# A change to a kernel

A Trainium2 kernel in raw Bass. Each change is traced through the code before it is run; then its result is given, and at the end why.

## The inputs

The reference program's inputs, by name, type and shape:

~~~text
L0_attn_q: float32 [1, 2048, 128]
L0_attn_W_query: float32 [16, 128, 8]
L0_attn_W_key: float32 [16, 128, 8]
L0_attn_W_val: float32 [16, 128, 8]
L0_attn_W_out: float32 [16, 8, 128]
L0_ffn_slot_init: float32 [64, 128]
L0_ffn_slot_scale: float32 [64, 1]
L0_ffn_w1: float32 [64, 256]
L0_ffn_b1: float32 [64]
L0_ffn_w2: float32 [64, 64]
L0_ffn_b2: float32 [64]
L0_ffn_gru_wih: float32 [384, 128]
L0_ffn_gru_whh: float32 [384, 128]
L0_ffn_gru_bih: float32 [384]
L0_ffn_gru_bhh: float32 [384]
L0_ffn_wv: float32 [128, 128]
L0_ffn_bv: float32 [128]
L0_ffn_wo: float32 [128, 128]
L0_ffn_bo: float32 [128]
L0_ffn_tau: float32 [1]
L0_c: float32 [1, 128]
L0_wmod: float32 [128, 768]
L1_attn_Wq: float32 [128, 128]
L1_attn_Wk: float32 [128, 128]
L1_attn_Wv: float32 [128, 128]
L1_attn_Wb: float32 [128]
L1_attn_ln_g: float32 [128]
L1_attn_ln_b: float32 [128]
L1_ffn_gate_w: float32 [64, 128]
L1_ffn_gate_b: float32 [64]
L1_ffn_expert_w: float32 [64, 128, 128]
L1_ffn_expert_b: float32 [64, 128]
L1_c: float32 [1, 128]
L1_wmod: float32 [128, 768]
L2_attn_Wr: float32 [128, 128]
L2_attn_Wk: float32 [128, 128]
L2_attn_Wv: float32 [128, 128]
L2_attn_Wo: float32 [128, 128]
L2_attn_W1: float32 [512, 128]
L2_attn_b1: float32 [512]
L2_attn_W2: float32 [128, 512]
L2_attn_b2: float32 [128]
L2_attn_ln1_g: float32 [128]
L2_attn_ln1_b: float32 [128]
L2_attn_ln2_g: float32 [128]
L2_attn_ln2_b: float32 [128]
L2_ffn_CB: float32 [128, 128]
L2_ffn_SCB: float32 [128]
L2_ffn_bias: float32 [128]
L2_c: float32 [1, 128]
L2_wmod: float32 [128, 768]
L3_attn_wq: float32 [128, 128]
L3_attn_wk: float32 [128, 128]
L3_attn_wv: float32 [128, 128]
L3_attn_wgq: float32 [128, 64]
L3_attn_wgk: float32 [128, 64]
L3_attn_wgv: float32 [128, 64]
L3_attn_r_out_w: float32 [64, 128]
L3_attn_gate_local_w: float32 [16, 8]
L3_attn_gate_remote_w: float32 [16, 8]
L3_attn_w_out: float32 [128, 128]
L3_ffn_centroids: float32 [8, 128]
L3_ffn_ln_g: float32 [128]
L3_ffn_ln_b: float32 [128]
L3_ffn_w1: float32 [8, 128, 512]
L3_ffn_b1: float32 [8, 512]
L3_ffn_w2: float32 [8, 512, 128]
L3_ffn_b2: float32 [8, 128]
L3_c: float32 [1, 128]
L3_wmod: float32 [128, 768]
~~~

## The kernel

This version passes the check below. Parts that the changes do not touch are left out, as marked.

~~~python
from contextlib import ExitStack
from itertools import accumulate
import numpy as np
import concourse.bass as bass
from concourse import mybir
F32 = mybir.dt.float32
BF16 = mybir.dt.bfloat16
I32 = mybir.dt.int32
U32 = mybir.dt.uint32
ALU = mybir.AluOpType
ACT = mybir.ActivationFunctionType
AX_X = mybir.AxisListType.X
P = 128
S = 2048
# ... lines 15 to 18 left out
SHIFT_A, SCALE_A, GATE_A, SHIFT_B, SCALE_B, GATE_B = range(6)
class Chain:
    def __init__(self, eng, sem):
        self.eng, self.sem, self.n = eng, sem, 0
# ... lines 23 to 38 left out
    def sb(self, name, shape, dt=F32):
        return self.ctx.enter_context(self.nc.sbuf_tensor(f"{self.name}_{name}", shape, dt))
    def ps(self, name, shape, dt=F32):
        return self.ctx.enter_context(self.nc.psum_tensor(f"{self.name}_{name}", shape, dt))
    def sem(self, name):
        return self.nc.alloc_semaphore(f"{self.name}_{name}")
# ... lines 45 to 56 left out
def bcast(ap, *shape):
    return ap.broadcast_to(list(shape))
# ... lines 59 to 70 left out
def mod_copies(act, g, layer, ps_cols, ps_rows, done):
    act.wait_ge(done, 1)
    at = 6 * layer
    for n, which, one in ((0, SHIFT_A, 0.0), (2, SCALE_A, 1.0)):
        act.activation(g.mod_cols[:, at + which:at + which + 4:3], ps_cols[:, n:n + 2], ACT.Identity, bias=one)
# ... lines 76 to 145 left out
        link = Chain(pool, self.step)
# ... lines 147 to 165 left out
def stage_norm_affine(nc, g, name, src, out, gain, add_of, next_mod=None):
    with Stage(nc, name) as st:
# ... lines 168 to 180 left out
        with st.block() as block:
# ... lines 182 to 193 left out
            def _(dve):
# ... lines 195 to 199 left out
                for t in range(NT + 2):
                    if t < NT:
                        step(dve.scalar_tensor_tensor(scaled[:, t % 3, :], src[:, t, :], mv[:, t, 0:1], gain,
                                                      ALU.subtract, ALU.mult))
# ... lines 204 to 208 left out
def stage_norm(nc, g, name, src, normed, turned=None, scale_col=None, shift_col=None, beside=None, next_mod=None,
               gating=None):
    with Stage(nc, name) as st:
# ... lines 212 to 227 left out
        with st.block() as block:
# ... lines 229 to 233 left out
            def _(dve):
                link = Chain(dve, chain)
                spread_of_tokens(dve, link, g, mv, var, std, rstd, corr, var_ready, std_ready)
                for t in range(NT):
                    dve.tensor_scalar(normed[:, t, :], src[:, t, :], mv[:, t, 0:1], rstd[:, t:t + 1],
                                      ALU.subtract, ALU.mult).then_inc(tile_normed, 1)
# ... lines 240 to 258 left out
            def _(act):
# ... lines 260 to 263 left out
                for j in range(NC4 if turned is not None else 0):
                    act.wait_ge(bank_full, j + 1)
                    act.activation(turned[:, c4(j)], ps[:, j, :], ACT.Identity, bias=shift_col, scale=scale_col)\
# ... lines 267 to 283 left out
GROUP = 4
# ... lines 285 to 295 left out
def rest_parts(link, eng, parts, rest, full, done):
    link(eng.tensor_tensor(rest, full, parts[0], ALU.subtract))
    link(eng.tensor_copy(parts[1], rest))
    eng.tensor_tensor(parts[2], rest, parts[1], ALU.subtract).then_inc(done, 1)
# ... lines 300 to 368 left out
def stage_l0_attend(nc, loads, g, V_aug, qp, kp, Q, K, ones_placed, O):
    LEAD = 4
    with Stage(nc, "l0att") as st:
        probs = st.sb("probs", [P, 2, NC4, BANK])
# ... lines 373 to 391 left out
        expd = st.sem("expd")
# ... lines 393 to 436 left out
        with st.block() as block:
# ... lines 438 to 466 left out
            def _(pe):
# ... lines 468 to 499 left out
                def values(h, kt, part):
# ... lines 501 to 503 left out
                    for c in range(NC4):
                        if part == 0:
                            pe.wait_ge(expd, (h * NT + kt) * NC4 + c + 1)
                        mm = pe.matmul(ps_v[32 * c:32 * c + 32, cols], V_aug[:, kt, h, :], probs[:, kt % 2, c, cols],
# ... lines 508 to 526 left out
                for h in range(L0_H):
                    pe.wait_ge(nm_placed[h % 2], 2 * 16 * (h // 2 + 1))
                    for kt in range(NT):
                        todo = list(plan[h, kt])
                        for pair in range(2):
                            n = (h * NT + kt) * NC4 + 2 * pair
                            if n >= 2:
                                pe.wait_ge(expd, n - 1)
# ... lines 535 to 549 left out
            def _(act):
# ... lines 551 to 557 left out
                for n in range(L0_H * NT * NC4):
# ... lines 559 to 564 left out
                    act.activation(probs[:, kt % 2, c, :], ps_s[:, n % 3, :], ACT.Exp).then_inc(expd, 1)
                copy_values(L0_H - 1)
            @block.vector
            def _(dve):
                link = Chain(dve, chain)
                def negate(h):
# ... lines 571 to 577 left out
                def normalise(h, src):
# ... lines 579 to 583 left out
                    dve.tensor_tensor(o, v[:, :, :, 0:L0_K], bcast(rden[:].unsqueeze(3), P, 4, NC4, L0_K),
                                      ALU.mult).then_inc(m_read, 1)
                for n in range(2 * NT):
                    dve.wait_ge(first_filled, 2 * (n + 1))
                    dve.tensor_reduce(half_negmax[:, 0, n // 2, n % 2:n % 2 + 1], first_scores[n % 4], AX_X, ALU.max,
                                      negate=True).then_inc(first_read, 1)
                for i, what in enumerate(turns):
                    if i in negate_before:
                        negate(negate_before[i])
# ... lines 593 to 595 left out
                    if what[0] == "max":
                        t, half = what[2:]
                        dve.tensor_reduce(half_negmax[:, h % 2, t, half:half + 1], src, AX_X, ALU.max,
                                          negate=True).then_inc(m_read, 1)
# ... lines 600 to 669 left out
SLOTS, TOPK, HID = 64, 8, 64
def stage_l0_route(nc, loads, g, alpha, alphaT, w):
    with Stage(nc, "l0route") as st:
# ... lines 673 to 683 left out
        top = st.sb("top", [P, NT, TOPK])
# ... lines 685 to 703 left out
        with st.block() as block:
# ... lines 705 to 725 left out
            def _(act):
                act.wait_ge(bias_ready, 1)
                for j in range(NC4):
                    act.wait_ge(hid_done, j + 1)
                    act.activation(hidT[0:HID, c4(j)], ps_h[:, j, :], ACT.Gelu, bias=bias1[:]).then_inc(hid_ready, 1)
                for t in range(NT):
                    if t == 0:
                        act.wait_ge(left_ready, 1)
                    act.activation(alpha[:, t, :], logits[:, t, :], ACT.Exp, bias=negtop[:, t:t + 1])\
# ... lines 735 to 743 left out
            def _(dve):
# ... lines 745 to 762 left out
                for t in range(NT):
                    link.mark(dve.max(top[:, t, :], logits[:, t, :]))
                link.wait()
                for t in range(NT):
                    link.mark(dve.match_replace(left[:, t, :], top[:, t, :], logits[:, t, :], -3e38))
                dve.tensor_scalar(negtop[:], top[:, :, 0], -1.0, None, ALU.mult).then_inc(left_ready, 1)
# ... lines 769 to 772 left out
                link(dve.tensor_reduce(total[:], alpha[:], AX_X, ALU.add))
                link(dve.reciprocal(total[:], total[:]))
                dve.tensor_tensor(alpha[:], alpha[:], bcast(total[:].unsqueeze(2), P, NT, SLOTS), ALU.mult)\
                   .then_inc(alpha_ready, 1)
def stage_l0_slots(nc, loads, g, alpha, alphaT, w):
    with Stage(nc, "l0slots") as st:
# ... lines 779 to 819 left out
        with st.block() as block:
# ... lines 821 to 867 left out
            def _(dve):
# ... lines 869 to 885 left out
                link(dve.tensor_tensor(hn[:], w.slots[:], n[:], ALU.subtract))
# ... lines 887 to 917 left out
def stage_l1_project(nc, loads, g, w):
    with Stage(nc, "l1proj") as st:
# ... lines 920 to 938 left out
        with st.block() as block:
# ... lines 940 to 970 left out
            def _(dve):
# ... lines 972 to 978 left out
                link(dve.tensor_reduce(ss[:], sq[:], AX_X, ALU.add))
# ... lines 980 to 982 left out
                link(dve.tensor_tensor(w.bv[:], w.bv[:], bcast(w.beta[:].unsqueeze(2), P, NT, P), ALU.mult))
# ... lines 984 to 989 left out
                dve.tensor_tensor(w.k[:], k_raw, bcast(norm[:].unsqueeze(2), P, NT, P), ALU.mult).then_inc(k_ready, 1)
                dve.wait_ge(k_ready, 1)
                dve.tensor_tensor(w.bk[:], w.k[:], bcast(w.beta[:].unsqueeze(2), P, NT, P), ALU.mult)
def stage_l1_chunks(nc, loads, g, w):
    with Stage(nc, "l1chunk") as st:
# ... lines 995 to 998 left out
        X = st.sb("X", [P, NT, P])
# ... lines 1000 to 1020 left out
        def mask(i, n):
            return bcast(masks[:, i:i + 1, :], P, n, P)
        with st.block() as block:
# ... lines 1024 to 1116 left out
            def _(dve):
                link = Chain(dve, chain)
                for j in range(NC4):
                    dve.wait_ge(g_done, j + 1)
                    src = (ps_y if j < 2 else ps_t)[:, j % 2, :].rearrange("p (t f) -> p t f", t=4)
                    dve.tensor_tensor(A[:, 4 * j:4 * j + 4, :], src, bcast(
                        w.beta[:, 4 * j:4 * j + 4].unsqueeze(2), P, 4, P), ALU.mult).then_inc(a_ready, 1)
# ... lines 1124 to 1129 left out
                for j in range(NC4):
                    dve.tensor_tensor(T[:, 4 * j:4 * j + 4, :], bcast(g.ident[:].unsqueeze(1), P, 4, P),
                                      C[:, 0, 4 * j:4 * j + 4, :], ALU.subtract).then_inc(t_init, 1)
                for n in range(NC4 * len(LEVELS)):
                    j, last = n % NC4, n >= NC4 * (len(LEVELS) - 1)
                    dve.wait_ge(tx_done, n + 1)
                    if not last:
                        dve.tensor_tensor(tiles(T, j), tiles(T, j), ps_t[:, n % 2, :], ALU.subtract)
                    dve.tensor_tensor(tiles(X, j), tiles(X, j), ps_x[:, n % 2, :], ALU.subtract)\
# ... lines 1139 to 1142 left out
def stage_l1_states(nc, loads, g, w, O):
    with Stage(nc, "l1state") as st:
# ... lines 1145 to 1156 left out
        with st.block() as block:
# ... lines 1158 to 1184 left out
            def _(dve):
                for c in range(NT):
# ... lines 1187 to 1190 left out
                    else:
                        dve.wait_ge(ws_done, c)
                        dve.tensor_tensor(V[:, c % 2, :], w.U[:, c, :], ps_v[:, c % 2, 0:P],
                                          ALU.subtract).then_inc(v_ready, 1)
# ... lines 1195 to 1202 left out
def gated_rows(pool, loads, gain, shift, g, gate_row, gated):
# ... lines 1204 to 1207 left out
    pool.tensor_tensor(g.x[:], g.x[:], bcast(shift[:].unsqueeze(1), P, NT, P), ALU.add).then_inc(gated, 1)
# ... lines 1209 to 1227 left out
EXPERTS = 64
# ... lines 1229 to 1231 left out
class Gating:
    def __init__(self, st, loads, idx):
        self.loads, self.idx = loads, idx
        self.logits = st.sb("logits", [P, NT, EXPERTS])
        self.top = st.sb("top", [P, NT, 8])
# ... lines 1237 to 1246 left out
    def choose(self, dve):
        link = Chain(dve, self.step)
        dve.wait_ge(self.loads.done, self.loads.all)
        bias = bcast(self.loads["l1_gate_b"][:].unsqueeze(1), P, 8, EXPERTS)
        for b in range(2):
            dve.wait_ge(self.logits_done, 2 * (b + 1))
            link(dve.tensor_tensor(self.logits[:, 8 * b:8 * b + 8, :],
                                   self.ps[:, b, :].rearrange("p (t s) -> p t s", t=8), bias, ALU.add))
            for t in range(8 * b, 8 * b + 8):
                link.mark(dve.max(self.top[:, t, :], self.logits[:, t, :]))
            link.wait()
            for t in range(8 * b, 8 * b + 8):
                link.mark(dve.max_index(self.idx[:, t, :], self.top[:, t, :], self.logits[:, t, :]))
def stage_l1_route(nc, loads, g, idx, slot, member, gang_expert):
    with Stage(nc, "l1route") as st:
# ... lines 1262 to 1285 left out
        with st.block() as block:
# ... lines 1287 to 1303 left out
            def _(dve):
# ... lines 1305 to 1307 left out
                dve.tensor_tensor(member[:], bcast(iota_row[:].unsqueeze(2), P, EXPERTS, NT),
                                  bcast(expert[:].unsqueeze(1), P, EXPERTS, NT), ALU.is_equal)\
# ... lines 1310 to 1320 left out
                link.mark(dve.tensor_tensor(first[:], gangs_upto[:], gangs[:], ALU.subtract))
                link(dve.tensor_scalar(ended[:], gangs_upto[:], iota[:], None, ALU.is_le))
                link(dve.tensor_reduce(gang_col[:], ended[:], AX_X, ALU.add))
# ... lines 1324 to 1327 left out
                link(dve.scalar_tensor_tensor(place[:], bcast(first[:].unsqueeze(2), P, EXPERTS, NT), float(GANG),
                                              place[:], ALU.mult, ALU.add))
                link(dve.tensor_tensor(own[:].rearrange("p t e -> p e t"), place[:], member[:], ALU.mult))
                link(dve.tensor_reduce(slot_f[:], own[:], AX_X, ALU.add))
# ... lines 1332 to 1334 left out
def stage_l1_experts(nc, d, g, loads, W, sorted_in, sorted_out, zeroed, weights_loaded, slot, member, gang_expert):
# ... lines 1336 to 1338 left out
    with Stage(nc, "l1exp") as st:
# ... lines 1340 to 1364 left out
        with st.block() as block:
# ... lines 1366 to 1434 left out
            def _(act):
# ... lines 1436 to 1439 left out
                for n in range(QUADS):
# ... lines 1441 to 1443 left out
                    act.activation(rowsT[:, n % 2, :], ps_t[:, n % 2, 0:2 * P], ACT.Identity,
                                   bias=mod_col(g, 1, SHIFT_B), scale=mod_col(g, 1, SCALE_B)).then_inc(rows_ready, 1)
            @block.vector
            def _(dve):
# ... lines 1448 to 1454 left out
                gates = bcast(gate[0:GANG, :].unsqueeze(1), GANG, 4, P)
# ... lines 1456 to 1466 left out
def layer1_experts(nc, d, g):
# ... lines 1468 to 1470 left out
    with Stage(nc, "l1ffn") as st:
# ... lines 1472 to 1481 left out
        for_bias = Loads(nc, d, st, "bias", "ident16", "l1_expert_b")
# ... lines 1483 to 1485 left out
        nc.sync.dma_start(sorted_in.rearrange("(p j k) f -> p j (k f)", p=P, k=ZEROS),
                          bcast(zeros[:].unsqueeze(1), P, rows, ZEROS * P)).then_inc(zeroed, 16)
# ... lines 1488 to 1513 left out
def lif(dve, name, X, U, groups, length, check, passes, m):
# ... lines 1515 to 1534 left out
    link = Chain(dve, m.step)
# ... lines 1536 to 1543 left out
    with dve.While(lambda: dve.snap(unsettled)):
        dve.sem_clear(m.step)
        link = Chain(dve, m.step)
# ... lines 1547 to 1551 left out
        link(dve.tensor_reduce(m.count[:, 0:1], differ, AX_X, ALU.add))
# ... lines 1553 to 1556 left out
        link(dve.tensor_reduce(m.differ[0:1, 0:1], m.count_turned[0:1, :], AX_X, ALU.add))
# ... lines 1558 to 1560 left out
def stage_l2_mix(nc, loads, g, h_tm, r):
    with Stage(nc, "l2mix") as st:
        w = loads["l2_wrkvo"]
        X = st.sb("X", [P, 3, S])
# ... lines 1565 to 1576 left out
        with st.block() as block:
# ... lines 1578 to 1598 left out
            def _(pool):
                pool.tensor_tensor(h_tm[:], g.xn[:], bcast(mod_row(g, 2, SCALE_A).unsqueeze(1), P, NT, P),
                                   ALU.mult).then_inc(h_scaled, 1)
                pool.wait_ge(h_scaled, 1)
                pool.tensor_tensor(h_tm[:], h_tm[:], bcast(mod_row(g, 2, SHIFT_A).unsqueeze(1), P, NT, P),
# ... lines 1604 to 1632 left out
def stage_l2_hidden(nc, loads, for_add, g, x1n, x1_tm, X):
    with Stage(nc, "l2hid") as st:
# ... lines 1635 to 1646 left out
        with st.block() as block:
# ... lines 1648 to 1656 left out
            def _(act):
# ... lines 1658 to 1660 left out
                for n in range(4 * NC4):
                    act.wait_ge(in_done, n + 1)
                    f = n // NC4
                    act.activation(tokens_of(X_steps, HIDDEN_LENGTH, f, n % NC4),
                                   by_chunk(ps[:, n % 8, :], HIDDEN_LENGTH), ACT.Identity, scale=0.5,
                                   bias=half_b[:, f:f + 1]).then_inc(in_copied, 1)
            @block.gpsimd
            def _(pool):
                pool.wait_ge(loads.done, loads.all)
                pool.tensor_tensor(x1_tm[:], x1n[:], bcast(gain[:].unsqueeze(1), P, NT, P), ALU.mult)\
                    .then_inc(x1_scaled, 1)
                pool.wait_ge(x1_scaled, 1)
                pool.tensor_tensor(x1_tm[:], x1_tm[:], bcast(shift[:].unsqueeze(1), P, NT, P), ALU.add)\
# ... lines 1674 to 1676 left out
def stage_l2_spikes(nc, loads, g, X, x1_tm):
    with Stage(nc, "l2spk") as st:
# ... lines 1679 to 1696 left out
        with st.block() as block:
# ... lines 1698 to 1712 left out
            def _(act):
                act.wait_ge(bias_ready, 1)
                act.wait_ge(h2_done, 1)
                for j in range(NC4):
                    act.activation(tokens_of(in_steps, OUT_LENGTH, 0, j), by_chunk(ps[:, j, :], OUT_LENGTH),
                                   ACT.Identity, scale=0.5, bias=half_b[:]).then_inc(h2_copied, 1)
# ... lines 1719 to 1741 left out
def layer2_spiking(nc, d, g):
    with Stage(nc, "l2") as st:
# ... lines 1744 to 1752 left out
        ln_cols = for_norm["l2_ln1cols"]
        nc.scalar.wait_ge(for_norm.done, for_norm.all)
        stage_l2_mix(nc, for_mix, g, h_tm, x1_tm)
        stage_norm(nc, g, "l2norm1", x1_tm, h_tm, g.hT, ln_cols[:, 0:1], ln_cols[:, 1:2])
        X = st.sb("X", [P, 4, S])
        stage_l2_hidden(nc, for_hidden, for_add, g, h_tm, x1_tm, X)
        stage_l2_spikes(nc, for_spikes, g, X, x1_tm)
        stage_norm_affine(nc, g, "l2norm2", x1_tm, g.x, for_add["l2_ln2g"][:], lambda t: g.x[:, t, :], next_mod=3)
def layer2_product(nc, d, g):
    with Stage(nc, "l2ffn") as st:
        loads = Loads(nc, d, st, "product", "l2_CBT", "l2_SCB", "l2_bias")
        adaln(nc, g, 2, SCALE_B, SHIFT_B)
        w = loads["l2_CBT"]
        scale = loads["l2_SCB"]
        bias = loads["l2_bias"]
        tmp = st.sb("tmp", [P, 2, 4, P])
        ps = st.ps("ps", [P, 4, BANK])
        rows_ready = st.sem("rows_ready")
        done = st.sem("done")
        shifted = st.sem("shifted")
        chain = st.sem("chain")
        with st.block() as block:
            @block.tensor
            def _(pe):
                pe.wait_ge(loads.done, loads.all)
                for t in range(NT):
                    mm = pe.matmul(ps[:, t // 4, c1(t % 4)], g.hT[:, c1(t)], w[:], start=True, stop=True)
                    if t % 4 == 3:
                        mm.then_inc(done, 1)
            @block.gpsimd
            def _(pool):
                pool.wait_ge(rows_ready, 1)
                pool.tensor_tensor(g.x[:], g.x[:], bcast(bias[:].unsqueeze(1), P, NT, P), ALU.add).then_inc(shifted, 1)
                pool.wait_ge(shifted, 1)
            @block.vector
            def _(dve):
                link = Chain(dve, chain)
                gate = mod_row(g, 2, GATE_B)
                dve.wait_ge(loads.done, loads.all)
                link(dve.tensor_scalar(scale[:], scale[:], 1.0 / 127.0, None, ALU.mult))
                link.mark(dve.tensor_tensor(scale[:], scale[:], gate, ALU.mult))
                dve.tensor_tensor(bias[:], bias[:], gate, ALU.mult).then_inc(rows_ready, 1)
                link.wait()
                for j in range(NC4):
                    dve.wait_ge(done, j + 1)
                    link(dve.tensor_tensor(tmp[:, j % 2], ps[:, j, :].rearrange("p (t f) -> p t f", t=4),
                                           bcast(scale[:].unsqueeze(1), P, 4, P), ALU.mult))
                    if j == 0:
                        dve.wait_ge(shifted, 1)
                    xs = g.x[:, 4 * j:4 * j + 4, :]
                    link(dve.tensor_tensor(xs, xs, tmp[:, j % 2], ALU.add))
                    tile_stats(dve, g, g.x, range(4 * j, 4 * j + 4))
WINDOW = 32
SPAN = P + WINDOW
L3_H, L3_K = 16, 8
LAT_H, LAT_K, LATENTS = 8, 8, 64
GROUP_BUFS = 3
BLOCKS = 8
MASK_ROWS = 2 * WINDOW + BLOCKS
L3_TERMS = MASK_ROWS + 6 * L3_K
L3_WITH_MAX = L3_TERMS + 3
def load_group(sp, Q, K, q_parts, k_parts, grp, loaded):
    for r in range(6):
        for operand, dram, part, at in ((Q, q_parts, SPLITS_Q[r], 0), (K, k_parts, SPLITS_K[r], WINDOW)):
            src = dram[part, GROUP * L3_K * grp:GROUP * L3_K * (grp + 1), :].rearrange("(h k) t -> k h t", k=L3_K)
            row = MASK_ROWS + r
            sp.dma_start(operand[grp % GROUP_BUFS][row:row + 6 * L3_K - 5:6, :, at:at + S], src)\
              .then_inc(loaded[grp % GROUP_BUFS], 16)
CONSTANT_ROWS = 16 * 3
def load_mask_rows(sp, d, Q, K, placed):
    for operand, name in ((Q, "local_mask_q"), (K, "local_mask_k")):
        sp.dma_start(operand[0][0:MASK_ROWS, 0, :], d[name]).then_inc(placed, 16)
def copy_mask_rows(copy, operand, buf, copied):
    heads = slice(1 if buf == 0 else 0, GROUP)
    n = heads.stop - heads.start
    copy(operand[buf][0:MASK_ROWS, heads, :],
         bcast(operand[0][0:MASK_ROWS, 0:1, :], MASK_ROWS, n, S + WINDOW)).then_inc(copied, 1)
def load_constant_rows(sp, d, Q, K, buf, placed):
    sp.dma_start(K[buf][L3_TERMS:L3_WITH_MAX], d["ones_l3"]).then_inc(placed, 16)
    sp.dma_start(K[buf][MASK_ROWS:L3_TERMS, :, 0:WINDOW], d["zeros_l3"][0:L3_TERMS - MASK_ROWS]).then_inc(placed, 16)
# ... lines 1833 to 1838 stand in the diff
        head_rows = loads["head_rows"]
        gate_w = loads["l3_gates"]
        gate_m = st.sb("gate_m", [P, 2, L3_H])
        causal = loads["lat_causal"]
        ident16 = loads["ident16"]
        gqT = st.sb("gqT", [LATENTS, S])
        pooled = st.sb("pooled", [P, LATENTS])
# ... lines 1846 to 1854 stand in the diff
        ps_a = st.ps("ps_a", [P, 4, BANK])
        ps_t = st.ps("ps_t", [P, 2, BANK])
        ps_r = st.ps("ps_r", [P, 2, BANK])
        gq_done = st.sem("gq_done")
        gq_copied = st.sem("gq_copied")
        pool_ready = st.sem("pool_ready")
        gkv_done = st.sem("gkv_done")
        gkv_ready = st.sem("gkv_ready")
        r_done = st.sem("r_done")
        r_copied = st.sem("r_copied")
        gm_ready = st.sem("gm_ready")
# ... lines 1866 to 1871 stand in the diff
        p_ready = st.sem("p_ready")
        turned = st.sem("turned")
        pt_copied = st.sem("pt_copied")
        rem_done = st.sem("rem_done")
        rem_copied = st.sem("rem_copied")
        chain = st.sem("chain")
        with st.block() as block:
            @block.sync
            def _(sp):
                sp.wait_ge(stored, 16 * 6)
                for grp in range(2):
                    load_group(sp, Q, K, q_parts, k_parts, grp, group_loaded)
            @block.tensor
            def _(pe):
                pe.wait_ge(loads.done, loads.all)
                for j in range(NC4):
                    pe.matmul(ps_a[0:LATENTS, j, :], wg[:, 0, :], g.hT[:, c4(j)], start=True, stop=True)\
                      .then_inc(gq_done, 1)
                pe.wait_ge(pool_ready, 1)
                for i in range(2):
                    mm = pe.matmul(ps_t[0:LATENTS, i, 0:LATENTS], wg[:, 1 + i, :], pooled[:], start=True, stop=True)
                mm.then_inc(gkv_done, 1)
                pe.wait_ge(gm_ready, 1)
                for t in range(NT):
                    mm = pe.matmul(ps_r[:, 0, 2 * L3_H * t:2 * L3_H * (t + 1)], q[:, c1(t)],
                                   gate_m[:].rearrange("p a h -> p (a h)"), start=True, stop=True)
                mm.then_inc(gates_done, 1)
                pe.wait_ge(gkv_ready, 2)
                for c in range(4):
                    mm = pe.matmul(ps_r[:, 1, c1(c)], gv[:, 2 * c:2 * c + 2, :].rearrange("p h n -> p (h n)"),
                                   r_out[:], start=True, stop=True)
                mm.then_inc(r_done, 1)
                def score(t):
# ... lines 1905 to 1911 stand in the diff
                              stop=True).then_inc(scored, 1)
                def turn(t):
                    pe.wait_ge(p_ready, t + 1)
                    if t == 0:
                        pe.wait_ge(gkv_ready, 2)
                    if t >= 2:
                        pe.wait_ge(pt_copied, t - 1)
                    p = probs[:, t % PROBS, :, :].rearrange("p h n -> p (h n)")
                    for c in range(4):
                        mm = pe.transpose(ps_t[:, t % 2, c1(c)], p[:, c1(c)], g.ident[:])
                    mm.then_inc(turned, 1)
                def values(t):
                    pe.wait_ge(pt_copied, t + 1)
                    if t < 2:
                        pe.wait_ge(r_copied, 1)
                        pe.wait_ge(gates_read, 1)
                    else:
                        pe.wait_ge(rem_copied, t - 1)
                    for c in range(4):
                        mm = pe.matmul(ps_r[:, t % 2, 0:P], PT[:, t % 2, c1(c)], R[:, c, :], start=(c == 0),
                                       stop=(c == 3))
                    mm.then_inc(rem_done, 1)
                score(0)
                score(1)
                for t in range(NT + 1):
                    if t + 2 < NT:
                        score(t + 2)
                    if t < NT:
                        turn(t)
                    if t >= 1:
                        values(t - 1)
            @block.scalar
            def _(act):
                for j in range(NC4):
                    act.wait_ge(gq_done, j + 1)
                    act.activation(gqT[:, c4(j)], ps_a[0:LATENTS, j, :], ACT.Identity, scale=LAT_K ** -0.5)\
                       .then_inc(gq_copied, 1)
                act.wait_ge(gates_done, 1)
                act.activation(gates[:].rearrange("p a t h -> p t a h"),
                               ps_r[:, 0, :].rearrange("p (t a h) -> p t a h", t=NT, a=2), ACT.Sigmoid,
                               scale=L3_K ** 0.5).then_inc(gates_read, 1)
                act.wait_ge(r_done, 1)
# ... lines 1954 to 1963 stand in the diff
                            act.wait_ge(rem_done, t - 2)
                        act.activation(PT[:, (t - 1) % 2, :], ps_t[:, (t - 1) % 2, :], ACT.Identity)\
                           .then_inc(pt_copied, 1)
            @block.gpsimd
            def _(pool):
                for t in range(NT):
                    pool.wait_ge(rden_ready, t + 1)
                    p = probs[:, t % PROBS]
                    pool.tensor_tensor(p, p, bcast(rden[:, t % 2, :].unsqueeze(2), P, LAT_H, LATENTS), ALU.mult)\
                        .then_inc(p_ready, 1)
                pool.wait_ge(p_ready, NT)
            @block.vector
            def _(dve):
                link = Chain(dve, chain)
                dve.wait_ge(loads.done, loads.all)
                link.mark(dve.tensor_scalar(gate_m[:, 0, :], head_rows[:], gate_w[:, 0:1], None, ALU.mult))
                dve.tensor_scalar(gate_m[:, 1, :], head_rows[:], gate_w[:, 1:2], None, ALU.mult).then_inc(gm_ready, 1)
                link(dve.tensor_reduce(pooled[:], g.hT[:].rearrange("p (n c) -> p n c", c=S // LATENTS), AX_X,
                                       ALU.add))
                dve.tensor_scalar(pooled[:], pooled[:], LATENTS / S, None, ALU.mult).then_inc(pool_ready, 1)
                dve.wait_ge(gkv_done, 1)
                for i, blocks in enumerate((gk, gv)):
                    dve.tensor_tensor(blocks[:], bcast(ps_t[0:LATENTS, i:i + 1, 0:LATENTS], LATENTS, LAT_H, LATENTS),
                                      bcast(head_rows[0:LATENTS, 0:LAT_H].unsqueeze(2), LATENTS, LAT_H, LATENTS),
                                      ALU.mult).then_inc(gkv_ready, 1)
                for operand in (Q, K):
                    copy_mask_rows(dve.tensor_copy, operand, 1, mask_copied)
                for t in range(NT + 3):
                    if t < NT:
# ... lines 1993 to 2007 stand in the diff
                    if t >= 3:
                        dve.wait_ge(rem_done, t - 2)
                        dve.tensor_copy(rem[:, t - 3, :], ps_r[:, (t - 3) % 2, 0:P]).then_inc(rem_copied, 1)
def stage_l3_local(nc, d, loads, g, V_aug, Q, K, q_parts, k_parts, loaded, constants_placed, mask_copied, O):
    NG = L3_H // GROUP
    TURN_BUFS, SCORE_BUFS = 3, 3
    with Stage(nc, "l3loc") as st:
        ident16 = loads["ident16"]
        negmax = st.sb("negmax", [P, GROUP, NT])
        rest = st.sb("rest", [P, GROUP, NT])
        nm = st.sb("nm", [P, GROUP, 3, NT], BF16)
        nm_rows = st.sb("nm_rows", [3 * NT, GROUP, P], BF16)
        probs = st.sb("probs", [P, 3, GROUP, SPAN])
        pv_sb = st.sb("pv_sb", [P, 2, BANK])
        rden = st.sb("rden", [P, 4, GROUP])
        ps_m = st.ps("ps_m", [P, TURN_BUFS, BANK])
        ps_s = st.ps("ps_s", [P, SCORE_BUFS, BANK])
        ps_v = st.ps("ps_v", [P, 2, BANK])
        m_done = st.sem("m_done")
        m_read = st.sem("m_read")
        nm_ready = st.sem("nm_ready")
        nm_placed = st.sem("nm_placed")
        scored = st.sem("scored")
        expd = st.sem("expd")
        pv_done = st.sem("pv_done")
        pv_copied = st.sem("pv_copied")
        chain = st.sem("chain")
        heads2 = lambda ap: ap.rearrange("p (h c) -> p h c", h=2)
        maxima_at = {(0, t): [(1, 10 + t)] for t in range(6)}
        maxima_at.update({(0, 8 + t): [(2, t)] for t in range(8)})
        maxima_at.update({(1, t): [(2, 8 + t)] for t in range(8)})
        maxima_at.update({(2, 2 + t): [(3, 2 * t), (3, 2 * t + 1)] for t in range(8)})
        nm_at = {(0, 7): 1, (1, 9): 2, (2, 11): 3}
        turns, place, plan, before = [], {}, {}, {}
        def add(what):
            place[what] = len(turns)
            turns.append(what)
        def add_maxima(grp, t):
            for half in range(2):
                add(("max", grp, t, half))
            if t == NT - 1:
                before.setdefault(len(turns), []).append(("negate", grp))
        for t in range(NT):
            add_maxima(0, t)
        for t in range(10):
            add_maxima(1, t)
            if t == 1:
                add(("nm", 0))
        plan["lead"] = list(turns)
        for grp in range(NG):
            for t in range(NT):
                at = len(turns)
                n = NC4 * grp + (t - 5) // 4
                if t % 4 == 1 and n >= 0:
                    before.setdefault(len(turns), []).append(("copy", n))
                if t % 4 == 2 and n >= 0 and t != 2 or t == 2 and grp >= 1:
                    add(("pv", NC4 * grp + (t - 6) // 4))
                for m in maxima_at.get((grp, t), ()):
                    add_maxima(*m)
                if (grp, t) in nm_at:
                    add(("nm", nm_at[grp, t]))
                plan[grp, t] = turns[at:]
        before.setdefault(len(turns), []).append(("copy", NC4 * NG - 1))
        add(("pv", NC4 * NG - 1))
        with st.block() as block:
            @block.sync
            def _(sp):
                load_group(sp, Q, K, q_parts, k_parts, 2, loaded)
                load_constant_rows(sp, d, Q, K, 2, constants_placed[2])
                sp.wait_ge(scored, 2 * NT)
                load_group(sp, Q, K, q_parts, k_parts, 3, loaded)
            @block.gpsimd
            def _(pool):
                for grp in range(NG):
                    pool.wait_ge(m_read, place["nm", grp] + 1)
                    for h in range(GROUP):
                        pool.dma_start(Q[grp % GROUP_BUFS][L3_TERMS:L3_WITH_MAX, h, 0:S], nm_rows[:, h, :])\
                            .then_inc(nm_placed, 16)
            @block.tensor
            def _(pe):
# ... lines 2088 to 2115 left out
                def values(n):
                    grp, t = n // NT, n % NT
                    pe.wait_ge(expd, 2 * (n + 1))
                    if t % 4 == 0 and n >= 8:
                        pe.wait_ge(pv_copied, n // 4 - 1)
                    for h in range(GROUP):
                        out = ps_v[32 * h:32 * h + 32, n // 4 % 2, c1(t % 4)]
                        mm = pe.matmul(out, V_aug[:, t, GROUP * grp + h, :], probs[:, n % 3, h, 0:P], start=True,
                                       stop=(t == 0), skip_group_check=True)
                    if t >= 1:
                        for h in range(GROUP):
                            out = ps_v[32 * h:32 * h + 32, n // 4 % 2, c1(t % 4)]
                            mm = pe.matmul(out[:, 0:WINDOW], V_aug[:, t - 1, GROUP * grp + h, :],
                                           probs[:, (n - 1) % 3, h, P:SPAN], start=False, stop=True,
# ... lines 2130 to 2133 left out
                for n in range(NG * NT):
# ... lines 2135 to 2137 left out
                    for half in range(2):
                        u = 2 * n + half
                        if u >= SCORE_BUFS:
                            pe.wait_ge(expd, u - SCORE_BUFS + 1)
# ... lines 2142 to 2155 left out
            def _(act):
                for operand in (Q, K):
                    copy_mask_rows(lambda out, in_: act.activation(out, in_, ACT.Identity), operand, 2, mask_copied[2])
                for u in range(2 * NG * NT):
# ... lines 2160 to 2163 left out
                    act.activation(probs[:, n % 3, 2 * half:2 * half + 2, :].rearrange("p h c -> p (h c)"),
                                   ps_s[:, u % SCORE_BUFS, 0:2 * SPAN], ACT.Exp).then_inc(expd, 1)
            @block.vector
            def _(dve):
                link = Chain(dve, chain)
                def negate(grp):
# ... lines 2170 to 2178 left out
                for i, what in enumerate(turns):
                    for action, number in before.get(i, ()):
                        (negate if action == "negate" else copy_values)(number)
# ... lines 2182 to 2185 left out
                    if what[0] == "max":
                        _, grp, t, half = what
                        dve.tensor_reduce(negmax[:, 2 * half:2 * half + 2, t], heads2(src[:, 0:2 * SPAN]), AX_X,
                                          ALU.max, negate=True).then_inc(m_read, 1)
# ... lines 2190 to 2195 left out
                    else:
# ... lines 2197 to 2201 left out
                        dve.tensor_tensor(o, v[:, :, :, 0:L3_K], bcast(rden[:].unsqueeze(3), P, 4, GROUP, L3_K),
                                          ALU.mult).then_inc(m_read, 1)
def stage_l3_mix(nc, O, rem, gates):
    with Stage(nc, "l3mix") as st:
# ... lines 2206 to 2209 left out
        gate = lambda i: bcast(gates[:, i, :, :].rearrange("p t h -> p (t h)").unsqueeze(2), P, NT * L3_H, L3_K)
# ... lines 2211 to 2270 left out
def stage_l3_experts(nc, loads, g, ln_cols, n_tm, h_tm, table):
    with Stage(nc, "l3exp") as st:
# ... lines 2273 to 2354 left out
        with st.block() as block:
# ... lines 2356 to 2363 left out
            def _(pool):
                def mask_ids(e):
                    pool.wait_ge(member_ready, e + 1)
                    pool.tensor_tensor(member_ids[:, e], id_parts[:], bcast(member[:, e, :].unsqueeze(2), P, NT, 2),
# ... lines 2368 to 2518 left out
            def _(act):
# ... lines 2520 to 2523 left out
                def passed_of(e, quarter):
# ... lines 2525 to 2528 left out
                    for t in range(4 * quarter, 4 * quarter + 4):
                        ins = act.activation(passed[:, e % 2, t, :], place_row[:], ACT.Sign,
                                             bias=neg_rank[:, e, t:t + 1])
# ... lines 2532 to 2541 left out
                def copy_rows(e):
# ... lines 2543 to 2545 left out
                    act.activation(rowsT[:, e % 2, :], ps_t[:, 0:CAP], ACT.Identity, bias=ln_cols[:, 1:2],
                                   scale=ln_cols[:, 0:1]).then_inc(rows_ready, 1)
                def gelu(e, f):
# ... lines 2549 to 2551 left out
                    act.activation(hid[:, e % 2, f, :], ps_h[:, f // 2, CAP * (f % 2):CAP * (f % 2) + CAP],
                                   ACT.Gelu_apprx_tanh, bias=b1[:, e, f:f + 1]).then_inc(hid_ready, 1)
# ... lines 2554 to 2578 left out
            def _(dve):
                link = Chain(dve, chain)
                gate = bcast(mod_row(g, 3, GATE_B).unsqueeze(1), P, HALVES, P)
# ... lines 2582 to 2594 left out
                def search(e, half, keys, lowest):
# ... lines 2596 to 2599 left out
                    for i in range(DIGITS):
                        link(dve.tensor_tensor(reach[:], bcast(keys.unsqueeze(1), P, CAND, NT),
                                               bcast(cands[:, 0, :].unsqueeze(2), P, CAND, NT), ALU.is_ge))
                        with nc.allow_low_precision(reason="counts up to 16 are exact in bfloat16"):
                            dve.tensor_reduce(part[:], reach[:], AX_X, ALU.add).then_inc(part_ready, 1)
# ... lines 2605 to 2610 left out
                        link(dve.tensor_scalar(enough[:], ps_c[:, 0, 0:CAND], float(CAP), 0.0, ALU.is_ge, ALU.add,
                                               accum_out=digit[:]))
                        link.mark(dve.scalar_tensor_tensor(result, digit[:], float(step), result, ALU.mult, ALU.add))
                        if i + 1 < DIGITS:
                            link.mark(dve.scalar_tensor_tensor(cands[:, 0, :], bcast(digit[:], P, CAND), float(step),
# ... lines 2616 to 2627 left out
                all_gates = bcast(mod_row(g, 3, GATE_B).unsqueeze(1), P, NT, P)
# ... lines 2629 to 2640 left out
                for e in range(LAST):
# ... lines 2642 to 2653 left out
                    link(dve.tensor_reduce(greater[:], more, AX_X, ALU.add))
# ... lines 2655 to 2668 left out
                for quarter in range(4):
                    ts = slice(4 * quarter, 4 * quarter + 4)
                    dve.tensor_tensor(passed[:, LAST % 2, ts, :], bcast(place_row[:].unsqueeze(1), P, 4, CAP + 1),
                                      bcast(last_rank[:, ts].unsqueeze(2), P, 4, CAP + 1),
# ... lines 2673 to 2694 left out
        def sb(name, shape, dt=F32):
            return ctx.enter_context(nc.sbuf_tensor(name, shape, dt))
# ... lines 2697 to 2718 left out
def lay_out(inp):
# ... lines 2720 to 2772 left out
    in_block, after = query // WINDOW % 2 == parity, query // WINDOW - block
    tokens = i + P * np.arange(NT)[None, :]
    d.update({
# ... lines 2776 to 2780 left out
        "lat_causal": neg(np.arange(LATENTS)[None, None, :] <= tokens[:, :, None] // (S // LATENTS)),
# ... lines 2782 to 2812 left out
~~~

## The check

Each version is built for the chip and then run in the instruction-level simulator with its race detector on. The run must end, and the outputs must be finite and agree with the reference within bounds. A version can fail by a data race, a semaphore race, a deadlock, NaN or inf, wrong values, a read of memory that it has not written, or a refusal by the build. The simulator fills memory that was never written with NaN and refuses most reads of bytes that still belong to an earlier tile. The race detector takes semaphore waits and drains, with what follows from them, as order. Queue order serves between TensorE's matmuls and transposes, except in the row-tile case below; on another engine it does not order a compute instruction's write after an earlier compute instruction's read, whatever the distance. It also counts as data races, when nothing orders them, two engines on one PSUM bank and 32-partition quadrant, reads included; two matmuls from different row tiles of one tiling mode into one bank and quadrant; and two Pool instructions in which different Q7 cores both read or both write the same 16 partitions, the cores being counted from each operand's start partition. A wait on an engine's compute instruction covers its earlier compute instructions. Most reads of SBUF or PSUM bytes last written under another tensor's name are refused, padding included.

## Change 1, to the kernel above

~~~diff
--- before.py
+++ after.py
@@ -1833,6 +1833,7 @@
     sp.dma_start(Q[buf][MASK_ROWS:L3_WITH_MAX, :, S:S + WINDOW], d["zeros_l3"]).then_inc(placed, 16)
 def stage_l3_latent(nc, loads, g, q, rem, gates, Q, K, q_parts, k_parts, stored, group_loaded, mask_copied):
     PROBS = 3
+    SUMMED = 4
     with Stage(nc, "l3lat") as st:
         wg = loads["l3_wg"]
         r_out = loads["l3_r_out"]
@@ -1846,9 +1847,9 @@
         gk = st.sb("gk", [LATENTS, LAT_H, LATENTS])
         gv = st.sb("gv", [LATENTS, LAT_H, LATENTS])
         R = st.sb("R", [P, 4, P])
-        sc = st.sb("sc", [P, 2, LAT_H, LATENTS])
+        sc = st.sb("sc", [P, 2, LAT_H - SUMMED, LATENTS])
         probs = st.sb("probs", [P, PROBS, LAT_H, LATENTS])
-        top = st.sb("top", [P, 2, LAT_H])
+        neg_top = st.sb("neg_top", [P, 2, LAT_H])
         den = st.sb("den", [P, 2, LAT_H])
         rden = st.sb("rden", [P, 2, LAT_H])
         PT = st.sb("PT", [P, 2, BANK])
@@ -1866,6 +1867,7 @@
         gates_done = st.sem("gates_done")
         gates_read = st.sem("gates_read")
         scored = st.sem("scored")
+        top_ready = st.sem("top_ready")
         sub_ready = st.sem("sub_ready")
         expd = st.sem("expd")
         rden_ready = st.sem("rden_ready")
@@ -1905,7 +1907,7 @@
                     if t < 4:
                         pe.wait_ge(gq_copied, NC4)
                     else:
-                        pe.wait_ge(sub_ready, t - 3)
+                        pe.wait_ge(expd, t - 3)
                     pe.matmul(ps_a[:, t % 4, :], ident16[:], bcast(causal[:, t:t + 1, :], P, LAT_H, LATENTS),
                               start=True, stop=False)
                     pe.matmul(ps_a[:, t % 4, :], gqT[:, c1(t)], gk[:].rearrange("p h n -> p (h n)"), start=False,
@@ -1954,10 +1956,17 @@
                 act.activation(R[:].rearrange("p c f -> p (c f)"), ps_r[:, 1, :], ACT.Identity).then_inc(r_copied, 1)
                 for t in range(NT + 1):
                     if t < NT:
-                        act.wait_ge(sub_ready, t + 1)
+                        act.wait_ge(top_ready, t + 1)
                         if t >= PROBS:
                             act.wait_ge(turned, t - PROBS + 1)
-                        act.activation(probs[:, t % PROBS], sc[:, t % 2], ACT.Exp).then_inc(expd, 1)
+                        if t >= 2:
+                            act.wait_ge(rden_ready, t - 1)
+                        for h in range(SUMMED):
+                            act.activation(probs[:, t % PROBS, h, :],
+                                           ps_a[:, t % 4, h * LATENTS:(h + 1) * LATENTS], ACT.Exp,
+                                           bias=neg_top[:, t % 2, h:h + 1], accum_out=den[:, t % 2, h:h + 1])
+                        act.wait_ge(sub_ready, t + 1)
+                        act.activation(probs[:, t % PROBS, SUMMED:], sc[:, t % 2], ACT.Exp).then_inc(expd, 1)
                     if t >= 1:
                         act.wait_ge(turned, t)
                         if t >= 3:
@@ -1993,15 +2002,17 @@
                         b = t % 2
                         dve.wait_ge(scored, t + 1)
                         s3 = ps_a[:, t % 4, :].rearrange("p (h n) -> p h n", h=LAT_H)
-                        link(dve.tensor_reduce(top[:, b, :], s3, AX_X, ALU.max))
                         if t >= 2:
                             dve.wait_ge(expd, t - 1)
-                        dve.tensor_tensor(sc[:, b], s3, bcast(top[:, b, :].unsqueeze(2), P, LAT_H, LATENTS),
-                                          ALU.subtract).then_inc(sub_ready, 1)
+                        dve.tensor_reduce(neg_top[:, b, :], s3, AX_X, ALU.max, negate=True).then_inc(top_ready, 1)
+                        dve.wait_ge(top_ready, t + 1)
+                        dve.tensor_tensor(sc[:, b], s3[:, SUMMED:, :],
+                                          bcast(neg_top[:, b, SUMMED:].unsqueeze(2), P, LAT_H - SUMMED, LATENTS),
+                                          ALU.add).then_inc(sub_ready, 1)
                     if 1 <= t <= NT:
                         b, pb = (t - 1) % 2, (t - 1) % PROBS
                         dve.wait_ge(expd, t)
-                        link(dve.tensor_reduce(den[:, b, :], probs[:, pb], AX_X, ALU.add))
+                        link(dve.tensor_reduce(den[:, b, SUMMED:], probs[:, pb, SUMMED:], AX_X, ALU.add))
                         if t >= 3:
                             dve.wait_ge(p_ready, t - 2)
                         dve.reciprocal(rden[:, b, :], den[:, b, :]).then_inc(rden_ready, 1)
~~~

### Trace

1. Hunks in order.
- H1: new constant `SUMMED = 4`.
- H2: `sc` shrinks to [P, 2, 4, 64]; `top` is renamed `neg_top` [P, 2, 8].
- H3: new semaphore `top_ready`.
- H4: PE `score(t)`, t ≥ 4, waits on `expd >= t - 3` in place of `sub_ready`; guards bank `ps_a[:, t % 4]`.
- H5: ACT waits `top_ready >= t + 1`, `turned`, and `rden_ready >= t - 1`; four Exp read `ps_a[:, t % 4, 64h:64h+64]` with bias `neg_top`, write `probs[:, t % 3, h]` and `accum_out=den[:, t % 2, h]`; then `sub_ready >= t + 1` and one Exp from `sc` into `probs[..., 4:]` with the `expd` increment.
- H6: DVE moves the `expd >= t - 1` wait above the reduce; the reduce writes `neg_top` with `negate=True` and increments `top_ready`; an add reads `s3[:, 4:, :]` from `ps_a[:, t % 4]` into `sc`; the `den` reduce covers heads 4 to 7.

2. Shapes and legality. `ps_a` is [P, 4, BANK] fp32, so index `t % 4` is one 2 KiB bank: 8 heads × 64 = 512 columns. The ACT slices are columns 0:64 up to 192:256; the DVE add reads 256:512. In the add, `s3[:, 4:, :]` is [P, 4, 64], the broadcast is [P, 4, 64], and `sc[:, b]` is [P, 4, 64]. It has one PSUM input only. ScalarE may read PSUM and takes a [P, 1] fp32 bias from SBUF. The last Exp maps [P, 4, 64] to [P, 4, 64]. SBUF use falls and one semaphore is added. The printed lines give the build no ground to refuse.

3. Values. `negate=True` gives −max; adding it equals the old subtraction, and Exp with bias −max gives exp(s − max). Heads 0 to 3 get their sums from the accumulator and heads 4 to 7 from the reduce; `reciprocal` reads all eight of `den[:, b, :]`. Columns 0:4 are written by ACT in trip t, columns 4:8 by DVE in trip t + 1, both before the reciprocal, so nothing unwritten is read.

4. `neg_top` slots. DVE writes slot t % 2 in trip t. ACT reads it after `top_ready >= t + 1`. The DVE add reads it after `dve.wait_ge(top_ready, t + 1)`, which closes the same-engine read-after-write. Overwrite of slot b at t = 2: earlier readers are ACT's four Exp of tile 0 and the DVE add of tile 0. `dve.wait_ge(expd, t - 1)` asks `expd >= 1`, the last Exp of tile 0; it covers the four earlier Exp and itself waited on `sub_ready >= 1`, so the add is covered too. At t = 15 the wait is `expd >= 14`, tile 13, slot 1. Ordered.

5. `sc` slots. The add at t overwrites `sc[:, b]`, last read by the Exp of tile t − 2, and the same `expd >= t - 1` stands ahead of it. ACT reads after `sub_ready >= t + 1`. Both directions hold.

6. `den` slots. ACT writes `den[:, t % 2, 0:4]`; the earlier reader is the reciprocal of tile t − 2, which brings `rden_ready` to t − 1, and ACT waits for exactly that: t = 2 needs 1, t = 15 needs 14. The reciprocal of tile t − 1 follows `dve.wait_ge(expd, t)`, an increment on a later ACT instruction than the four accumulating ones. DVE's write of `den[:, b, 4:]` for tile u follows `expd >= u + 1`, and ACT tile u waited on `rden_ready >= u - 1`, so the old reciprocal read is ordered through ACT. No race here.

7. `probs` slots. ACT writes slot t % 3 after `turned >= t - 2`; transposes of tile t − 3 waited on `p_ready`, which followed `rden_ready` and the `den` reduce. The wait stands above the new Exp, so they inherit it.

8. PE against `ps_a`. `score(4)` rewrites bank 0 after `expd >= 1`, covering ACT's reads of tile 0 and, through `sub_ready >= 1`, DVE's reduce and add. `score(15)` needs `expd >= 12`, tile 11, bank 3. ACT's read of the bank follows `top_ready`, whose reduce waited on `scored >= t + 1`. The early `gqT` copies out of `ps_a` are covered by `gq_copied >= NC4` for t < 4.

9. ACT against DVE on `ps_a[:, t % 4]`. Is the DVE add kept apart from the four Exp? Trip 0: DVE runs the reduce on bank 0, `top_ready` becomes 1. Two waits are released by this one increment: `dve.wait_ge(top_ready, t + 1)` and `act.wait_ge(top_ready, t + 1)`. DVE goes on to the add reading bank 0, columns 256:512, 128 partitions. ACT goes on to four Exp reading bank 0, columns 0:256, 128 partitions.
- Is the add before the Exp? `act.wait_ge(sub_ready, t + 1)` stands after the `for h in range(SUMMED)` loop. At t = 0 the only other ACT waits upstream are `gq_done`, `gates_done`, `r_done`, none tied to the add; the `turned` and `rden_ready` waits are skipped.
- Are the Exp before the add? The four carry no increment, and the DVE waits ahead of the add are `scored`, `expd >= t - 1` (tile t − 2, skipped at t = 0) and `top_ready`.
- Middle trip, t = 5, bank 1: ACT waits `top_ready >= 6`, `turned >= 3`, `rden_ready >= 4`, and earlier `turned >= 4`, `rem_done >= 2` in trip 4. `rden_ready = 4` comes from DVE trip 4, before the add of trip 5. None follows that add. t = 15, bank 3, has the same pattern.
So two engines read one bank and all four quadrants with no order. The Trainium skill, page "PSUM — Partial Sum Buffer", states that a ScalarE read with a VectorE read on one bank and quadrant collides, disjoint columns included. The check counts this as a data race, reads included. The pair is unordered on every schedule.

10. Deadlock. DVE trip t needs `scored >= t + 1` and `expd >= t`; ACT trip t needs DVE trip t, `rden_ready >= t - 1` (DVE trip t − 1), then `turned >= t`. PE issues `score(t + 2)` before `turn(t)`; it needs `expd >= t - 1`, ACT tile t − 2, which depends only on `turned >= t - 2` and earlier work. `turn(t)` needs `p_ready >= t + 1`, from DVE trip t + 1, needing `score(t + 1)`, already issued. No cycle forms.

11. Semaphore counts. `top_ready` has one incrementer, DVE, in order, 16 in all; the highest wait is 16. `expd` stays at one per tile. No wait can be met by a different increment.

12. Weighing. Shapes, values, SBUF slots and counts close. The one fault is step 9: ACT's four Exp and DVE's add share bank `ps_a[:, 0]` at tile 0 with nothing between them, and again at every tile. It is met before any output is compared. The forecast is a data race reported as a PSUM bank conflict.

Verdict before the run: it fails with a data race (chance of passing: 4 in 100).

### Result

The version failed with a data race.

~~~text
PsumBankConflict: PSUM bank conflict (core 0): Activation READ(l3lat_ps_a) and the earlier DVE READ(l3lat_ps_a) both use PSUM bank 0, partitions 0-31, and nothing orders them: the earlier instruction is DVE instruction #2535 and engine Activation is only synchronized with DVE instructions through #2534.
Prior Instruction I-19211 : DVE TensorTensor wait:S[l3lat_top_ready]>=1 out=[dt.float32@l3lat_sc_set:[[512, 128], [1, 256]]] in=[dt.float32@l3lat_ps_a_set+256:[[2048, 128], [1, 256]], dt.float32@l3lat_neg_top_set+4:[[16, 128], [1, 4], [0, 64]]] op=AluOpType.add  update:S[l3lat_sub_ready]++1
Current Instruction I-18976 : ACT Activation wait:S[l3lat_top_ready]>=1 out=[dt.float32@l3lat_probs_set:[[1536, 128], [1, 64]], dt.float32@l3lat_den_set:[[16, 128], [1, 1]]] in=[dt.float32@l3lat_ps_a_set:[[2048, 128], [1, 64]], dt.float32@l3lat_neg_top_set:[[16, 128], [1, 1]], 1, 0] func=ActivationFunctionType.Exp 
~~~

## Trying a fix

Step 9 found it: the DVE TensorTensor #2535 and the first ACT Exp, both released by `l3lat_top_ready` >= 1, read bank 0; ACT is synchronized with DVE only through #2534. The four Exp need the wait on `sub_ready` ahead of them, which already marks the add.

~~~diff
--- before.py
+++ after.py
@@ -1957,5 +1957,5 @@
                 for t in range(NT + 1):
                     if t < NT:
-                        act.wait_ge(top_ready, t + 1)
+                        act.wait_ge(sub_ready, t + 1)
                         if t >= PROBS:
                             act.wait_ge(turned, t - PROBS + 1)
@@ -1966,5 +1966,4 @@
                                            ps_a[:, t % 4, h * LATENTS:(h + 1) * LATENTS], ACT.Exp,
                                            bias=neg_top[:, t % 2, h:h + 1], accum_out=den[:, t % 2, h:h + 1])
-                        act.wait_ge(sub_ready, t + 1)
                         act.activation(probs[:, t % PROBS, SUMMED:], sc[:, t % 2], ACT.Exp).then_inc(expd, 1)
                     if t >= 1:
~~~

Every Exp of tile t now follows the DVE add of tile t, and through it the reduce that writes `neg_top`. DVE next reads another bank of `ps_a`, and PE rewrites this one only after `expd`. The add waits only for `expd` of tile t - 2, so no cycle forms. `top_ready` still orders reduce before add. The accumulator into `den` is the remaining risk, since this path has not yet run to the end. Chance of passing: 90 in 100.

The patched version passed the check.

The patched version passed, so the run supports the forecast, the accumulator into `den` included; it was not run on a chip. The patch cures the fault. It gives up the overlap of the four Exp with the add of their tile, and `top_ready` now serves DVE alone. "The add waits only for `expd` of tile t - 2" is too narrow: `scored >= t + 1` and `top_ready >= t + 1` also stand ahead of it.

## Why change 1 failed

The rule comes from the Trainium skill, "PSUM — Partial Sum Buffer": a ScalarE read and a VectorE read on one bank and quadrant collide, disjoint columns included. Before the change ACT read the scores from `sc` in SBUF, so no Exp touched this bank.

A chip could go wrong too, since nothing keeps the two reads from overlapping: that page reports status 1004 and mostly wrong data for colliding readers (not run for this kernel).

The trace in hindsight. Step 9 decided it and holds. One side remark in step 10 is off: the Exp that brings `expd` to t - 1, ACT tile t - 2, stands behind `turned >= t - 3` from the trip before, because the `turned >= t - 2` wait comes after it. The finding that no cycle forms is not affected. Step 2 took `BANK` as 512 from left-out lines; the message's stride of 2048 over four banks confirms that value. The patched version keeps the accumulator outputs, the `den` split and the `expd` wait in `score`, so its pass supports steps 2 to 8 in the simulator only, apart from the places in steps 4 and 8 that rest on ACT's `top_ready` wait, which it replaces by the later `sub_ready` wait. The trace named no second fault, and the run showed none.

To carry over. When a change lets ScalarE and VectorE both access one PSUM bank and quadrant, check that one engine's access is ordered after the other's, by a wait on that access's own semaphore or on something that follows its completion. A shared upstream wait and disjoint columns do not keep two engines apart on one bank and quadrant.
